# A change to a kernel

A Trainium2 kernel in raw Bass. Each change is traced through the code before it is run; then its result is given, and at the end why.

## The kernel

This version passes the check below. Lines that stand in the diff are not repeated here, as marked.

~~~python
from contextlib import ExitStack
import concourse.bass as bass
from concourse import mybir
F32 = mybir.dt.float32
F32R = mybir.dt.float32r
ALU = mybir.AluOpType
ACT = mybir.ActivationFunctionType
AX_X = mybir.AxisListType.X
P = 128
HEADS = 16
EPS = 1e-8
CLAMP = 256.0
DMA = 16
def build(nc, xT, condT, wT, affT, aff_b, lin_b, block_ones, token_mask, head_diag, dim_eye, outT):
    F, NT = xT.shape
    SD, B = condT.shape
    HD = F // HEADS
    KB = F // P
    SB = SD // P
    HR = P // HD
    T = 256
    N = NT // T
    PER_BATCH = NT // B // T
    TB = T // HR
    TG = P // HEADS
    NG = T // TG
    GJ = NG // HR
    NC = HEADS + HD
    SU = NG // GJ
    PB = 512 // P
    NPB = GJ // PB
    W = TB // HR
    DEPTH = 4
    NX1 = DEPTH + 1
    NLB = 3
    GAIN = (float(SD) ** -0.5, 1.0, 1.0)
    SCALE = float(HD) ** -0.5
    L0, K, O = range(3)
    assert HR == 4 and TG == 8 and GJ * NC <= 512 and NG * HEADS == 512 and W == 2 * GJ
    xT_v = xT.rearrange("(k p) t -> p k t", p=P)
    outT_v = outT.rearrange("(k p) t -> p k t", p=P)
    with ExitStack() as ctx:
        def sb(name, shape, dt=F32):
            return ctx.enter_context(nc.sbuf_tensor(name, [P] + shape, dt))
        def ps(name, shape):
            return ctx.enter_context(nc.psum_tensor(name, [P] + shape, F32))
        def sem(name):
            return ctx.enter_context(nc.semaphore(name))
        w_hi = [sb(f"w_hi{l}", [KB, F], F32R) for l in range(3)]
        w_lo = [sb(f"w_lo{l}", [KB, F], F32R) for l in range(3)]
        style = [sb(f"style{l}", [KB, B]) for l in range(3)]
        style_sq = [sb(f"style_sq{l}", [KB, B]) for l in range(3)]
        demod = [sb(f"demod{l}", [KB, B]) for l in range(3)]
        norm = [sb(f"norm{l}", [KB, B]) for l in range(3)]
        affb_sb = [sb(f"affb{l}", [KB]) for l in range(3)]
        bias_sb = [sb(f"bias{l}", [KB]) for l in range(3)]
        cond_sb = sb("cond", [SB, B])
        ones_f = sb("ones_f", [P])
        ones_r = sb("ones_r", [P], F32R)
        tok_mask = sb("tok_mask", [TG])
        diag = sb("diag", [HEADS])
        eye = sb("eye", [HD])
        x_sb = sb("x", [2, KB, T])
        x1_sb = sb("x1", [NX1, KB, T])
        x_hi, x_lo = sb("x_hi", [KB, T], F32R), sb("x_lo", [KB, T], F32R)
        x1_hi, x1_lo = sb("x1_hi", [KB, T], F32R), sb("x1_lo", [KB, T], F32R)
        kx_sb = sb("kx", [2, KB, T])
        k_rhs = sb("k_rhs", [NC, TB])
        k_bd = sb("k_bd", [HR * HEADS, TB])
        sv_sb = sb("sv", [2, NG, NC])
        mx = sb("mx", [NG])
        mx_hi, mx_lo = sb("mx_hi", [NG], F32R), sb("mx_lo", [NG], F32R)
        md_hi, md_lo = sb("md_hi", [NG, HEADS], F32R), sb("md_lo", [NG, HEADS], F32R)
        ex = sb("ex", [NG, HEADS])
        ex_hi, ex_lo = sb("ex_hi", [NG, HEADS], F32R), sb("ex_lo", [NG, HEADS], F32R)
        rcp = sb("rcp", [NG, HEADS])
        err = sb("err", [NG, HEADS])
        prob = sb("prob", [NG, HEADS])
        p_bd = sb("p_bd", [NG, TG, HEADS])
        y_sb = sb("y", [HEADS, HR, W])
        yr_sb = sb("yr", [KB, T])
        y_hi, y_lo = sb("y_hi", [2, KB, T], F32R), sb("y_lo", [2, KB, T], F32R)
        o_sb = sb("o", [2, KB, T])
        def halves(t, a, b, n=2):
            names = [f"d{d}" for d in range(len(t.shape) - 1)]
            flat = t.rearrange(f"p {' '.join(names)} -> p ({' '.join(names)})")
            return [flat[:, h * a * b:(h + 1) * a * b].rearrange("p (a b) -> p a b", a=a) for h in range(n)]
        aff_v = [halves(t, SB, F, 1)[0] for t in (o_sb[:, 0], y_sb[:, :, :, :], yr_sb[:, :, :])]
        w_raw = halves(p_bd[:, :, :, :], KB, F) + halves(sv_sb[:, :, :, :], KB, F, 1)
        w_sq = halves(k_bd[:, :, :], KB, F, 1) + halves(x1_sb[:, 1:NX1], KB, F)
        lin_ps = ps("lin_ps", [NLB, 512])
# ... lines 92 to 98 stand in the diff
        st_o = [sem(f"st_o{i}") for i in range(2)]
# ... lines 100 to 140 stand in the diff
            def load_x(c):
                if c >= 2:
                    sp.wait_ge(v_x1, 2 * (c - 1))
                sp.dma_start(x_sb[:, c % 2], xT_v[:, :, c * T:(c + 1) * T]).then_inc(ld_x[c % 2], DMA)
# ... lines 145 to 183 stand in the diff
        @block.tensor
        def _(pe):
            operands = {L0: (x_hi, x_lo), K: (x1_hi, x1_lo)}
# ... lines 187 to 204 stand in the diff
            def styles(l):
                pe.wait_ge(ld_first, DMA * FIRST)
                if l:
                    pe.wait_ge(ld_small, DMA * SMALL)
                    pe.wait_ge(v_style, l)
                for m in range(KB):
                    for s in range(SB):
                        mm = pe.matmul(y_ps[:, 0, (l * KB + m) * B:(l * KB + m + 1) * B],
                                       aff_v[l][:, s, m * P:(m + 1) * P], cond_sb[:, s, :],
                                       start=(s == 0), stop=(s == SB - 1))
                mm.then_inc(pe_style, 1)
# ... lines 216 to 222 stand in the diff
                for m in range(KB):
                    for k in range(KB):
                        mm = pe.matmul(y_ps[:, 1, (l * KB + m) * B:(l * KB + m + 1) * B],
# ... lines 226 to 244 stand in the diff
                    mm = pe.matmul(cd_ps[:, :], ones_r[:, :], r[:, :, :].rearrange("p g h -> p (g h)"),
                                   start=(r is hi), stop=(r is lo))
# ... lines 247 to 252 stand in the diff
                    if q % PB == 0 and c:
                        pe.wait_ge(a_y, NPB * (c - 1) + q // PB + 1)
                    for j in range(HR):
                        grp = j * GJ + q
                        mm = pe.matmul(y_ps[HD * j:HD * (j + 1), q // PB, (q % PB) * P:(q % PB + 1) * P],
                                       sv_sb[:, c % 2, grp, HEADS:NC],
# ... lines 259 to 285 stand in the diff
                act.wait_ge(pe_lin, done(l, c, m))
                b = c // PER_BATCH
                src = lin_ps[:, block_no[(l, c, m)] % NLB, 0:T]
                if l == O:
                    src = src.rearrange("p (j b w) -> p j b w", j=HR, b=HR)
                act.activation(out, src, ACT.Identity, bias=bias_sb[l][:, m:m + 1],
                               scale=demod[l][:, m, b:b + 1]).then_inc(a_lin, 1)
            def hi_part(l, c, h, out, src, raised):
                b = c // PER_BATCH
                for k in range(h * KB // 2, (h + 1) * KB // 2):
                    a = act.activation(out[:, k], src[:, k], ACT.Copy, scale=style[l][:, k, b:b + 1])
                a.then_inc(raised, 1)
            def x_hi_of(c, h):
                act.wait_ge(ld_x[c % 2], DMA * (c // 2 + 1))
# ... lines 300 to 336 stand in the diff
            def guess_reciprocal(c):
                act.wait_ge(pe_d, c + 1)
                act.activation(rcp[:], cd_ps[:, :].rearrange("p (g h) -> p g h", h=HEADS), ACT.Ln).then_inc(a_ln, 1)
                act.wait_ge(a_ln, c + 1)
                act.activation(rcp[:], rcp[:], ACT.Exp, scale=-1.0).then_inc(a_rcp, 1)
            def x1_hi_of(c, h):
                if c and h == 0:
                    act.wait_ge(pe_lin, done(K, c - 1, KB - 1))
                act.wait_ge(v_x1, 2 * c + h + 1)
# ... lines 346 to 351 stand in the diff
            def evacuate_scores(c, j):
# ... lines 353 to 359 stand in the diff
                               s_ps[:, j % 2, 0:GJ * NC].rearrange("p (g n) -> p g n", n=NC),
                               ACT.Copy).then_inc(a_sv, 1)
# ... lines 362 to 367 stand in the diff
                               ACT.Copy).then_inc(a_y, 1)
# ... lines 369 to 413 stand in the diff
                b = c // PER_BATCH
                dve.wait_ge(made, 2 * c + h + 1)
                for k in range(h * KB // 2, (h + 1) * KB // 2):
                    v = dve.scalar_tensor_tensor(out=out[:, k], in0=src[:, k], scalar=style[l][:, k, b:b + 1],
                                                 in1=hi[:, k], op0=ALU.mult, op1=ALU.subtract)
                v.then_inc(raised, 1)
            def x_lo_of(c, h):
                lo_part(L0, c, h, x_lo, x_sb[:, c % 2], x_hi, a_xhi, v_xlo)
            def x1_lo_of(c, h):
                lo_part(K, c, h, x1_lo, x1_sb[:, c % NX1], x1_hi, a_x1hi, v_x1lo)
            def y_lo_of(c, h):
                lo_part(O, c, h, y_lo[:, c % 2], yr_sb, y_hi[:, c % 2], a_yhi, v_ylo)
            def style_of(l):
                dve.wait_ge(pe_style, l + 1)
                dve.scalar_tensor_tensor(
                    out=style[l][:], in0=y_ps[:, 0, l * KB * B:(l + 1) * KB * B].rearrange("p (k b) -> p k b", b=B),
                    scalar=GAIN[l], in1=affb_sb[l][:].unsqueeze(2).to_broadcast([P, KB, B]),
# ... lines 431 to 470 stand in the diff
                dve.tensor_scalar(x1h, x1h, CLAMP, -CLAMP, ALU.min, ALU.max).then_inc(v_clip, 1)
                dve.wait_ge(v_clip, 2 * c + h + 1)
                dve.tensor_tensor(x1h, x1h, x_sb[:, c % 2, h * half:(h + 1) * half], ALU.add).then_inc(v_x1, 1)
            def maxima(c):
                dve.wait_ge(a_sv, SU * (c + 1))
                dve.tensor_reduce(out=mx[:], in_=sv_sb[:, c % 2, :, 0:HEADS], axis=AX_X,
                                  op=ALU.max).then_inc(v_max, 1)
                dve.wait_ge(v_max, c + 1)
                dve.tensor_copy(mx_hi[:], mx[:]).then_inc(v_mhi, 1)
                dve.wait_ge(v_mhi, c + 1)
                dve.tensor_tensor(mx_lo[:], mx[:], mx_hi[:], ALU.subtract).then_inc(v_mlo, 1)
                dve.wait_ge(v_mlo, c + 1)
                for src, dst in ((mx_hi, md_hi), (mx_lo, md_lo)):
                    v = dve.tensor_tensor(dst[:], src[:].unsqueeze(2).to_broadcast([P, NG, HEADS]),
                                          diag[:].unsqueeze(1).to_broadcast([P, NG, HEADS]), ALU.mult)
                v.then_inc(v_diag, 1)
            def finish(c, h):
                oh = o_sb[:, c % 2, h * half:(h + 1) * half]
                dve.wait_ge(a_lin, done(O, c, (h + 1) * half - 1))
                dve.tensor_tensor(oh, oh, x1_sb[:, c % NX1, h * half:(h + 1) * half], ALU.add).then_inc(v_out, 1)
            half = KB // 2
            def refine_reciprocal(c):
                dve.wait_ge(a_rcp, c + 1)
                dve.tensor_tensor(err[:], rcp[:], cd_ps[:, :].rearrange("p (g h) -> p g h", h=HEADS),
                                  ALU.mult).then_inc(v_err, 1)
                dve.wait_ge(v_err, c + 1)
                dve.scalar_tensor_tensor(out=rcp[:], in0=err[:], scalar=2.0, in1=rcp[:],
                                         op0=ALU.subtract, op1=ALU.mult).then_inc(v_rcp, 1)
                dve.wait_ge(v_rcp, c + 1)
                dve.scalar_tensor_tensor(out=prob[:], in0=rcp[:], scalar=-1.0, in1=ex[:],
                                         op0=ALU.mult, op1=ALU.mult).then_inc(v_prob, 1)
# ... lines 502 to 508 stand in the diff
                dve.wait_ge(pe_c, c + 1)
                dve.tensor_tensor(ex[:], sv_sb[:, c % 2, :, 0:HEADS],
                                  cd_ps[:, :].rearrange("p (g h) -> p g h", h=HEADS),
                                  ALU.subtract).then_inc(v_sub, 1)
            def split_exponentials(c):
                dve.wait_ge(a_exp, c + 1)
                dve.tensor_copy(ex_hi[:], ex[:]).then_inc(v_ehi, 1)
                dve.wait_ge(v_ehi, c + 1)
# ... lines 517 to 542 stand in the diff
           ("L1_cond_o_w", "L1_cond_o_aff_w", "L1_cond_o_aff_b", "L1_cond_o_b"))
def kernel(**inputs):
    import numpy as np
    import concourse.bacc as bacc
    from concourse.bass_utils import run_bass_kernel_spmd
    x = np.asarray(inputs["x"])
    B, L, F = x.shape
    part = np.arange(P)
    cols = lambda v: np.ascontiguousarray(np.asarray(v).reshape(F // P, P).T)
    turned = lambda a: np.ascontiguousarray(np.asarray(a).T)
    arrays = {"xT": turned(x.reshape(B * L, F)), "condT": turned(inputs["cond_512"])}
    for l, (w, aw, ab, b) in enumerate(_LAYERS):
        arrays[f"wT{l}"], arrays[f"affT{l}"] = turned(inputs[w]), turned(inputs[aw])
        arrays[f"aff_b{l}"], arrays[f"lin_b{l}"] = cols(inputs[ab]), cols(inputs[b])
    HD = F // HEADS
    arrays["block_ones"] = (part[:, None] // HEADS == part[None, :] // HEADS).astype(np.float32)
    arrays["token_mask"] = (part[:, None] // HEADS == np.arange(P // HEADS)[None, :]).astype(np.float32)
    arrays["head_diag"] = (part[:, None] % HEADS == np.arange(HEADS)[None, :]).astype(np.float32)
    arrays["dim_eye"] = (part[:, None] % HD == np.arange(HD)[None, :]).astype(np.float32)
    nc = bacc.Bacc("TRN2", target_bir_lowering=False, num_devices=1)
    d = {n: nc.dram_tensor(n, a.shape, mybir.dt.from_np(a.dtype), kind="ExternalInput").ap() for n, a in arrays.items()}
    outT = nc.dram_tensor("outT", (F, B * L), F32, kind="ExternalOutput").ap()
    three = lambda n: [d[f"{n}{l}"] for l in range(3)]
    build(nc, d["xT"], d["condT"], three("wT"), three("affT"), three("aff_b"), three("lin_b"),
          d["block_ones"], d["token_mask"], d["head_diag"], d["dim_eye"], outT)
    r = run_bass_kernel_spmd(nc, [arrays], core_ids=[0])
    return np.ascontiguousarray(r.results[0]["outT"].T).reshape(B, L, F)
~~~

## The check

Each version is built for the chip and then run in the instruction-level simulator with its race detector on. The run must end, and the outputs must be finite and agree with the reference within bounds. A version can fail by a data race, a semaphore race, a deadlock, NaN or inf, wrong values, a read of memory that it has not written, or a refusal by the build. The simulator fills memory that was never written with NaN and refuses most reads of bytes that still belong to an earlier tile.

## Change 1, to the kernel above

~~~diff
--- before.py
+++ after.py
@@ -92,7 +92,7 @@
         s_ps = ps("s_ps", [2, 512])
         cd_ps = ps("cd_ps", [512])
         y_ps = ps("y_ps", [NPB, 512])
-        ld_const = [sem(f"ld_const{l}") for l in range(3)]
+        ld_w = [[sem(f"ld_w{l}_{h}") for h in range(2)] for l in range(3)]
         ld_first, ld_small = sem("ld_first"), sem("ld_small")
         ld_x = [sem(f"ld_x{i}") for i in range(2)]
         ld_kbd = sem("ld_kbd")
@@ -100,41 +100,67 @@
         g_zero = sem("g_zero")
         v_eye = sem("v_eye")
         pe_style, v_style = sem("pe_style"), sem("v_style")
-        v_ssq, v_wsq, g_wsq = sem("v_ssq"), sem("v_wsq"), sem("g_wsq")
+        v_ssq, a_wsq, g_wsq = sem("v_ssq"), sem("a_wsq"), sem("g_wsq")
         pe_norm, v_norm, a_norm, v_demod = sem("pe_norm"), sem("v_norm"), sem("a_norm"), sem("v_demod")
         a_whi, v_wlo, a_ones = sem("a_whi"), sem("v_wlo"), sem("a_ones")
         pe_lin, a_lin = sem("pe_lin"), sem("a_lin")
         a_xhi, v_xlo = sem("a_xhi"), sem("v_xlo")
         v_clip, v_x1 = sem("v_clip"), sem("v_x1")
         a_x1hi, v_x1lo = sem("a_x1hi"), sem("v_x1lo")
-        a_krhs = sem("a_krhs")
+        a_krhs, v_krhs = sem("a_krhs"), sem("v_krhs")
         pe_s, a_sv = sem("pe_s"), sem("a_sv")
         v_max, v_mhi, v_mlo, v_diag = sem("v_max"), sem("v_mhi"), sem("v_mlo"), sem("v_diag")
         pe_c, v_sub, a_exp = sem("pe_c"), sem("v_sub"), sem("a_exp")
         v_ehi, v_elo, pe_d = sem("v_ehi"), sem("v_elo"), sem("pe_d")
         a_ln, a_rcp, v_err, v_rcp = sem("a_ln"), sem("a_rcp"), sem("v_err"), sem("v_rcp")
-        v_prob, v_pbd = sem("v_prob"), sem("v_pbd")
-        pe_pv, a_y, v_yr = sem("pe_pv"), sem("a_y"), sem("v_yr")
+        v_prob, v_pbd, a_pbd = sem("v_prob"), sem("v_pbd"), sem("a_pbd")
+        pe_pv, a_y, v_yr, a_yr = sem("pe_pv"), sem("a_y"), sem("v_yr"), sem("a_yr")
         a_yhi, v_ylo = sem("a_yhi"), sem("v_ylo")
         v_out = sem("v_out")
+        def blocks(l, c, ms=range(KB)):
+            return [("lin", l, c, m) for m in ms] if c >= 0 else []
+        def score_units(c, js=range(SU)):
+            return [("scores", c, j) for j in js] if c >= 0 else []
+        def one(step, c):
+            return [(step, c)] if c >= 0 else []
         def pe_steps(i):
-            def blocks(l, c):
-                return [("lin", l, c, m) for m in range(KB)] if 0 <= c < N else []
-            def one(step, c):
-                return [(step, c)] if 0 <= c < N else []
-            l0, k, h = blocks(L0, i), blocks(K, i), KB // 2
-            o = blocks(O, i - 4)
-            return (l0[:h] + one("max", i - 2) + l0[h:] + [("setup", K)] * (i == 0) + [("setup", O)] * (i == 1)
-                    + o[:1] + one("sum", i - 2) + o[1:] + k
-                    + one("scores", i - 1) + one("pv", i - 2))
+            if i == 0:
+                return (blocks(L0, 0, [0]) + [("norms", L0)] + blocks(L0, 0, [1, 2]) + [("styles", K)]
+                        + blocks(L0, 0, [3]) + [("norms", K), ("styles", O)] + blocks(K, 0))
+            if i == 1:
+                return blocks(L0, 1) + [("norms", O)] + blocks(K, 1) + score_units(0)
+            if i < DEPTH:
+                return (blocks(L0, i, [0, 1]) + one("max", i - 2) + blocks(L0, i, [2, 3]) + one("sum", i - 2)
+                        + score_units(i - 1) + blocks(K, i) + one("pv", i - 2))
+            return (blocks(L0, i, [0, 1]) + one("max", i - 2) + blocks(L0, i, [2, 3]) + blocks(O, i - 4, [0, 1])
+                    + one("sum", i - 2) + blocks(O, i - 4, [2, 3]) + blocks(K, i) + score_units(i - 1)
+                    + one("pv", i - 2))
+        last = N - 1
+        SHARED = N - 3
+        pe_program = one("styles", L0) + [step for i in range(N) for step in pe_steps(i)]
+        pe_program += (
+            blocks(O, last - 3, [0]) + one("max", last - 1) + blocks(O, last - 3, [1])
+            + score_units(last, [0, 1]) + one("sum", last - 1) + score_units(last, [2, 3])
+            + blocks(O, last - 3, [2, 3]) + one("max", last) + one("pv", last - 1)
+            + blocks(O, last - 2, [0]) + one("sum", last) + blocks(O, last - 2, [1, 2, 3])
+            + blocks(O, last - 1, [0]) + one("pv", last) + blocks(O, last - 1, [1, 2, 3]) + blocks(O, last))
         block_no = {}
-        ITER = N + DEPTH
-        for i in range(ITER):
-            for step in pe_steps(i):
-                if step[0] == "lin":
-                    block_no[step[1:]] = len(block_no)
+        for step in pe_program:
+            if step[0] == "lin":
+                block_no[step[1:]] = len(block_no)
         def done(l, c, m):
             return block_no[(l, c, m)] + 1
+        def heads_to_partitions(copy, j):
+            y_v = y_sb[:, :, :, :].rearrange("p h b w -> p h (b w)")
+            for hr in range(HR):
+                inst = copy(yr_sb[HD * hr:HD * (hr + 1), :, j * TB:(j + 1) * TB], y_v[HD * j:HD * (j + 1), hr::HR, :])
+            return inst
+        def kx_to_block(copy, c, part):
+            tb, h = part // 2, part % 2
+            for hr in range(h * HR // 2, (h + 1) * HR // 2):
+                inst = copy(k_rhs[HD * tb:HD * (tb + 1), hr:HEADS:HR, :],
+                            kx_sb[HD * hr:HD * (hr + 1), c % 2, :, tb * TB:(tb + 1) * TB])
+            return inst
         block = ctx.enter_context(nc.Block())
         @block.sync
         def _(sp):
@@ -145,39 +171,60 @@
             def load_affine(l, landed):
                 sp.dma_start(aff_v[l], affT[l].rearrange("(s p) f -> p s f", p=P)).then_inc(landed, DMA)
                 sp.dma_start(affb_sb[l][:], aff_b[l]).then_inc(landed, DMA)
+            def load_weights(l, h):
+                ks = slice(h * KB // 2, (h + 1) * KB // 2)
+                sp.dma_start(w_raw[l][:, ks], wT[l].rearrange("(k p) f -> p k f", p=P)[:, ks]).then_inc(
+                    ld_w[l][h], DMA)
+            def spread_k(c):
+                if c == 0:
+                    sp.wait_ge(g_zero, 1)
+                else:
+                    sp.wait_ge(pe_s, SU * c)
+                for tb in range(HR):
+                    if c == last and tb >= HR // 2:
+                        sp.wait_ge(v_krhs, 2 * (tb + 1) - HR)
+                    else:
+                        sp.wait_ge(a_krhs, 2 * (HR * c + tb + 1))
+                    sp.dma_start(k_bd[HD * tb:HD * (tb + 1), tb * HEADS:(tb + 1) * HEADS, :],
+                                 k_rhs[HD * tb:HD * (tb + 1), 0:HEADS, :]).then_inc(ld_kbd, DMA)
+            def store(c, h, parts):
+                ks = slice(h * KB // parts, (h + 1) * KB // parts)
+                sp.wait_ge(v_out, 2 * c + 2 * (h + 1) // parts)
+                sp.dma_start(outT_v[:, ks, c * T:(c + 1) * T], o_sb[:, c % 2, ks]).then_inc(st_o[c % 2], DMA)
             sp.dma_start(cond_sb[:], condT.rearrange("(s p) b -> p s b", p=P)).then_inc(ld_first, DMA)
             load_affine(L0, ld_first)
             load_x(0)
-            for l in (K, O):
-                sp.dma_start(w_raw[l], wT[l].rearrange("(k p) f -> p k f", p=P)).then_inc(ld_const[l], DMA)
-                load_affine(l, ld_small)
+            load_weights(L0, 0)
+            load_weights(L0, 1)
+            load_affine(K, ld_small)
+            load_weights(K, 0)
+            load_weights(K, 1)
             for l in range(3):
                 sp.dma_start(bias_sb[l][:], lin_b[l]).then_inc(ld_small, DMA)
+            load_affine(O, ld_small)
             for src, dst in [(block_ones, ones_f), (token_mask, tok_mask), (head_diag, diag), (dim_eye, eye)]:
                 sp.dma_start(dst[:], src).then_inc(ld_small, DMA)
-            for i in range(ITER):
+            load_weights(O, 0)
+            load_weights(O, 1)
+            for i in range(N):
                 if i + 1 < N:
                     load_x(i + 1)
-                c = i - 1
-                if 0 <= c < N:
-                    if c == 0:
-                        sp.wait_ge(g_zero, 1)
-                    else:
-                        sp.wait_ge(pe_s, SU * c)
-                    for tb in range(HR):
-                        sp.wait_ge(a_krhs, 2 * (HR * c + tb + 1))
-                        sp.dma_start(k_bd[HD * tb:HD * (tb + 1), tb * HEADS:(tb + 1) * HEADS, :],
-                                     k_rhs[HD * tb:HD * (tb + 1), 0:HEADS, :]).then_inc(ld_kbd, DMA)
-                c = i - 4
-                if 0 <= c < N:
-                    sp.wait_ge(v_out, 2 * (c + 1))
-                    sp.dma_start(outT_v[:, :, c * T:(c + 1) * T], o_sb[:, c % 2]).then_inc(st_o[c % 2], DMA)
+                if i >= 1:
+                    spread_k(i - 1)
+                if i >= DEPTH:
+                    store(i - 4, 0, 1)
+            spread_k(last)
+            for c in range(N - DEPTH, last):
+                store(c, 0, 1)
+            for h in range(2):
+                store(last, h, 2)
             for b in range(2):
-                sp.wait_ge(st_o[b], DMA * len(range(b, N, 2)))
+                sp.wait_ge(st_o[b], DMA * (len(range(b, N, 2)) + (b == last % 2)))
         @block.gpsimd
         def _(pool):
             for l in (K, O):
-                pool.wait_ge(ld_const[l], DMA)
+                for h in range(2):
+                    pool.wait_ge(ld_w[l][h], DMA)
                 pool.tensor_tensor(w_sq[l], w_raw[l], w_raw[l], ALU.mult).then_inc(g_wsq, 1)
             pool.wait_ge(pe_norm, 1)
             pool.memset(k_bd[:, :, :], 0.0).then_inc(g_zero, 1)
@@ -187,18 +234,19 @@
             split = {L0: (a_xhi, v_xlo), K: (a_x1hi, v_x1lo), O: (a_yhi, v_ylo)}
             def linear(l, c, m):
                 n = block_no[(l, c, m)]
-                if m == 0:
-                    pe.wait_ge(split[l][0], 2 * (c + 1))
-                    pe.wait_ge(split[l][1], 2 * (c + 1))
-                    if c == 0:
-                        pe.wait_ge(a_whi, l + 1)
-                        pe.wait_ge(v_wlo, l + 1)
                 if n >= NLB:
                     pe.wait_ge(a_lin, n - NLB + 1)
                 hi, lo = (y_hi[:, c % 2], y_lo[:, c % 2]) if l == O else operands[l]
                 passes = [(k, w, r) for k in range(KB)
                           for w, r in ((w_hi[l], hi), (w_hi[l], lo), (w_lo[l], hi))]
                 for q, (k, w, r) in enumerate(passes):
+                    if m == 0 and q in (0, len(passes) // 2):
+                        h = int(q > 0)
+                        pe.wait_ge(split[l][0], 2 * c + h + 1)
+                        pe.wait_ge(split[l][1], 2 * c + h + 1)
+                        if c == 0:
+                            pe.wait_ge(a_whi, 2 * l + h + 1)
+                            pe.wait_ge(v_wlo, 2 * l + h + 1)
                     mm = pe.matmul(lin_ps[:, n % NLB, 0:T], w[:, k, m * P:(m + 1) * P], r[:, k, :],
                                    start=(q == 0), stop=(q == len(passes) - 1))
                 mm.then_inc(pe_lin, 1)
@@ -216,7 +264,7 @@
             def norms(l):
                 pe.wait_ge(v_ssq, l + 1)
                 if l == L0:
-                    pe.wait_ge(v_wsq, 1)
+                    pe.wait_ge(a_wsq, 1)
                 else:
                     pe.wait_ge(g_wsq, l)
                     pe.wait_ge(v_norm, l)
@@ -226,19 +274,19 @@
                                        w_sq[l][:, k, m * P:(m + 1) * P], style_sq[l][:, k, :],
                                        start=(k == 0), stop=(k == KB - 1))
                 mm.then_inc(pe_norm, 1)
-            def scores(c):
-                pe.wait_ge(ld_kbd, DMA * HR * (c + 1))
-                if c == 0:
-                    pe.wait_ge(v_eye, 1)
-                for j in range(SU):
-                    if SU * c + j >= 2:
-                        pe.wait_ge(a_sv, SU * c + j - 1)
-                    for q in range(GJ):
-                        for u in range(2):
-                            g = j * W + 2 * q + u
-                            mm = pe.matmul(s_ps[64 * u:64 * u + 64, j % 2, q * NC:(q + 1) * NC],
-                                           k_bd[:, :, g], k_rhs[:, :, g], start=True, stop=True)
-                    mm.then_inc(pe_s, 1)
+            def scores(c, j):
+                if j == 0:
+                    pe.wait_ge(ld_kbd, DMA * HR * (c + 1))
+                    if c == 0:
+                        pe.wait_ge(v_eye, 1)
+                if SU * c + j >= 2:
+                    pe.wait_ge(a_sv, SU * c + j - 1)
+                for q in range(GJ):
+                    for u in range(2):
+                        g = j * W + 2 * q + u
+                        mm = pe.matmul(s_ps[64 * u:64 * u + 64, j % 2, q * NC:(q + 1) * NC],
+                                       k_bd[:, :, g], k_rhs[:, :, g], start=True, stop=True)
+                mm.then_inc(pe_s, 1)
             def over_token(c, ready, hi, lo, raised):
                 pe.wait_ge(ready, c + 1)
                 for r in (hi, lo):
@@ -247,6 +295,8 @@
                 mm.then_inc(raised, 1)
             def pv(c):
                 pe.wait_ge(v_pbd, c + 1)
+                if c >= SHARED:
+                    pe.wait_ge(a_pbd, c - SHARED + 1)
                 if c == 0:
                     pe.wait_ge(v_norm, 3)
                 for q in range(GJ):
@@ -259,27 +309,18 @@
                                        p_bd[:, grp].rearrange("p t h -> p (t h)"), start=True, stop=True)
                     if q % PB == PB - 1:
                         mm.then_inc(pe_pv, 1)
-            styles(L0)
-            norms(L0)
-            for i in range(ITER):
-                for step in pe_steps(i):
-                    if step[0] == "lin":
-                        linear(*step[1:])
-                    elif step[0] == "setup":
-                        styles(step[1])
-                        norms(step[1])
-                    elif step[0] == "pv":
-                        pv(step[1])
-                    elif step[0] == "scores":
-                        scores(step[1])
-                    elif step[0] == "max":
-                        if step[1] == 0:
-                            pe.wait_ge(a_ones, 1)
-                        else:
-                            pe.wait_ge(v_err, step[1])
-                        over_token(step[1], v_diag, md_hi, md_lo, pe_c)
-                    else:
-                        over_token(step[1], v_elo, ex_hi, ex_lo, pe_d)
+            def maxima_over_token(c):
+                if c == 0:
+                    pe.wait_ge(a_ones, 1)
+                else:
+                    pe.wait_ge(v_err, c)
+                over_token(c, v_diag, md_hi, md_lo, pe_c)
+            def sums_over_token(c):
+                over_token(c, v_elo, ex_hi, ex_lo, pe_d)
+            stages = {"lin": linear, "styles": styles, "norms": norms, "scores": scores, "pv": pv,
+                      "max": maxima_over_token, "sum": sums_over_token}
+            for stage, *args in pe_program:
+                stages[stage](*args)
         @block.scalar
         def _(act):
             def evacuate(l, c, m, out):
@@ -300,37 +341,37 @@
                 if c:
                     act.wait_ge(pe_lin, done(L0, c - 1, KB - 1))
                 hi_part(L0, c, h, x_hi, x_sb[:, c % 2], a_xhi)
-            def layer_setup(l):
-                act.wait_ge(ld_const[l], DMA)
-                act.activation(w_hi[l][:], w_raw[l], ACT.Copy).then_inc(a_whi, 1)
+            def weights_hi(l, h):
+                ks = slice(h * KB // 2, (h + 1) * KB // 2)
+                act.wait_ge(ld_w[l][h], DMA)
+                act.activation(w_hi[l][:, ks], w_raw[l][:, ks], ACT.Copy).then_inc(a_whi, 1)
             def roots(l):
                 act.wait_ge(v_norm, l + 1)
                 act.activation(norm[l][:], norm[l][:], ACT.Sqrt).then_inc(a_norm, 1)
             def copy_k(c, part):
-                tb, h = part // 2, part % 2
                 if part == 0:
                     act.wait_ge(a_lin, done(K, c, KB - 1))
                     if c:
                         act.wait_ge(pe_s, SU * c)
-                for hr in range(h * HR // 2, (h + 1) * HR // 2):
-                    a = act.activation(k_rhs[HD * tb:HD * (tb + 1), hr:HEADS:HR, :],
-                                       kx_sb[HD * hr:HD * (hr + 1), c % 2, :, tb * TB:(tb + 1) * TB], ACT.Copy)
-                a.then_inc(a_krhs, 1)
-            act.dma_start(w_raw[0], wT[0].rearrange("(k p) f -> p k f", p=P)).then_inc(ld_const[0], DMA)
-            layer_setup(L0)
+                kx_to_block(act.copy, c, part).then_inc(a_krhs, 1)
             act.wait_ge(v_style, 1)
             x_hi_of(0, 0)
+            weights_hi(L0, 0)
             x_hi_of(0, 1)
+            weights_hi(L0, 1)
+            act.activation(w_sq[L0], w_raw[L0], ACT.Square).then_inc(a_wsq, 1)
+            weights_hi(K, 0)
             roots(L0)
-            layer_setup(K)
+            weights_hi(K, 1)
             act.wait_ge(ld_small, DMA * SMALL)
             act.activation(ones_r[:], ones_f[:], ACT.Copy).then_inc(a_ones, 1)
             act.wait_ge(v_demod, 1)
             def roots_of_k(_):
                 roots(K)
                 act.wait_ge(v_demod, 2)
+            def weights_hi_of_o(_, h):
+                weights_hi(O, h)
             def roots_of_o(_):
-                layer_setup(O)
                 roots(O)
                 act.preload_act_table_set("natural_log_exp_and_others")
                 act.wait_ge(v_demod, 3)
@@ -346,6 +387,8 @@
                 hi_part(K, c, h, x1_hi, x1_sb[:, c % NX1], a_x1hi)
             def y_hi_of(c, h):
                 act.wait_ge(v_yr, c + 1)
+                if c >= SHARED:
+                    act.wait_ge(a_yr, c - SHARED + 1)
                 if c >= 2:
                     act.wait_ge(pe_lin, done(O, c - 2, KB - 1))
                 hi_part(O, c, h, y_hi[:, c % 2], yr_sb, a_yhi)
@@ -353,7 +396,7 @@
                 if c >= 2 and j == 0:
                     act.wait_ge(pe_pv, NPB * (c - 1))
                 if c == 0 and j == 0:
-                    act.wait_ge(v_wlo, 3)
+                    act.wait_ge(v_wlo, 6)
                     act.wait_ge(g_wsq, 2)
                 act.wait_ge(pe_s, SU * c + j + 1)
                 act.activation(sv_sb[:, c % 2, j * GJ:(j + 1) * GJ, :],
@@ -362,6 +405,8 @@
             def evacuate_y(c, k):
                 if c and k == 0:
                     act.wait_ge(v_yr, c)
+                    if c > SHARED:
+                        act.wait_ge(a_yr, c - SHARED)
                 act.wait_ge(pe_pv, NPB * c + k + 1)
                 act.activation(y_sb[:, :, :, k * 2 * PB:(k + 1) * 2 * PB].rearrange("p h b w -> p w b h"),
                                y_ps[:, k, :].rearrange("p (w b h) -> p w b h", b=HR, h=HEADS),
@@ -369,45 +414,85 @@
             def exponentials(c):
                 act.wait_ge(v_sub, c + 1)
                 act.activation(ex[:], ex[:], ACT.Exp, scale=SCALE).then_inc(a_exp, 1)
-            for i in range(ITER):
+            def spread_some(c):
+                act.wait_ge(v_prob, c + 1)
+                act.wait_ge(pe_pv, NPB * c)
+                for t in range(TG // 2, TG):
+                    a = act.activation(p_bd[:, :, t, :], prob[:], ACT.Copy, scale=tok_mask[:, t:t + 1])
+                a.then_inc(a_pbd, 1)
+            def copy_some_y(c):
+                act.wait_ge(a_y, NPB * (c + 1))
+                act.wait_ge(a_yhi, 2 * c)
+                act.wait_ge(v_ylo, 2 * c)
+                a = None
+                for j in range(HR // 2, HR):
+                    a = heads_to_partitions(act.copy, j)
+                a.then_inc(a_yr, 1)
+            def l0_out(c, m):
+                if m == 0 and c >= NX1:
+                    act.wait_ge(v_out, 2 * (c - DEPTH))
+                if m == 0 and c in (1, 3):
+                    act.wait_ge(pe_norm, 2 if c == 1 else 3)
+                evacuate(L0, c, m, x1_sb[:, c % NX1, m])
+            def k_out(c, m):
+                if m == 0 and c >= 2:
+                    act.wait_ge(a_krhs, 2 * HR * (c - 1))
+                evacuate(K, c, m, kx_sb[:, c % 2, m])
+            def o_out(c, m):
+                if m == 0 and c >= 2:
+                    act.wait_ge(st_o[c % 2], DMA * (c // 2))
+                evacuate(O, c, m, o_sb[:, c % 2, m].rearrange("p (b j w) -> p j b w", b=HR, j=HR))
+            def act_steps(i):
                 c0, c1, c2, c3, c4 = range(i, i - 5, -1)
-                if 5 <= i < N:
-                    act.wait_ge(v_out, 2 * (i - 4))
-                if i in (1, 3):
-                    act.wait_ge(pe_norm, 2 if i == 1 else 3)
-                def l0_out(c, m):
-                    evacuate(L0, c, m, x1_sb[:, c % NX1, m])
-                def k_out(c, m):
-                    if m == 0 and c >= 2:
-                        act.wait_ge(a_krhs, 2 * HR * (c - 1))
-                    evacuate(K, c, m, kx_sb[:, c % 2, m])
-                def o_out(c, m):
-                    if m == 0 and c >= 2:
-                        act.wait_ge(st_o[c % 2], DMA * (c // 2))
-                    evacuate(O, c, m, o_sb[:, c % 2, m].rearrange("p (b j w) -> p j b w", b=HR, j=HR))
+                if i == 0:
+                    return [(0, l0_out, 0), (0, l0_out, 1), (0, l0_out, 2), (0, l0_out, 3),
+                            (0, x1_hi_of, 0), (0, x1_hi_of, 1), (0, roots_of_k), (1, x_hi_of, 0), (1, x_hi_of, 1),
+                            (0, k_out, 0), (0, weights_hi_of_o, 0), (0, k_out, 1), (0, weights_hi_of_o, 1),
+                            (0, k_out, 2), (0, k_out, 3), (0, copy_k, 0), (0, copy_k, 1)]
+                if i == 1:
+                    return [(0, copy_k, 2), (1, l0_out, 0), (0, copy_k, 3), (0, copy_k, 4), (1, l0_out, 1),
+                            (0, copy_k, 5), (0, copy_k, 6), (1, l0_out, 2), (0, copy_k, 7), (1, l0_out, 3),
+                            (1, x1_hi_of, 0), (1, x1_hi_of, 1), (0, roots_of_o), (2, x_hi_of, 0), (1, k_out, 0),
+                            (2, x_hi_of, 1), (1, k_out, 1), (1, k_out, 2), (1, k_out, 3)] + [
+                            (0, evacuate_scores, j) for j in range(SU)] + [(1, copy_k, 0), (1, copy_k, 1)]
+                if i < DEPTH:
+                    return [
+                        (c1, copy_k, 2), (c0, l0_out, 0), (c1, copy_k, 3), (c1, copy_k, 4), (c0, l0_out, 1),
+                        (c1, copy_k, 5), (c1, copy_k, 6), (c0, l0_out, 2), (c2, exponentials), (c1, copy_k, 7),
+                        (c0, l0_out, 3), (c0, x1_hi_of, 0), (c0, x1_hi_of, 1), (c2, guess_reciprocal),
+                        (c1, evacuate_scores, 0), (i + 1, x_hi_of, 0), (c1, evacuate_scores, 1), (i + 1, x_hi_of, 1),
+                        (c1, evacuate_scores, 2), (c3, y_hi_of, 0), (c1, evacuate_scores, 3), (c3, y_hi_of, 1),
+                        (c0, k_out, 0), (c0, k_out, 1), (c0, k_out, 2), (c0, k_out, 3),
+                        (c2, evacuate_y, 0), (c0, copy_k, 0), (c2, evacuate_y, 1), (c0, copy_k, 1)]
                 order = [
-                    (c0, l0_out, 0), (c1, copy_k, 2), (c0, l0_out, 1), (c1, copy_k, 3), (c0, l0_out, 2),
-                    (c2, exponentials), (c0, l0_out, 3), (c0, x1_hi_of, 0),
-                    (c4, o_out, 0), (c0, x1_hi_of, 1), (c2, guess_reciprocal), (c4, o_out, 1),
-                    (c1, copy_k, 4), (c4, o_out, 2), (c1, copy_k, 5), (c4, o_out, 3), (c1, copy_k, 6),
-                    (0 - i, roots_of_k), (1 - i if i else -1, roots_of_o),
-                    (c0, k_out, 0), (c1, copy_k, 7), (c0, k_out, 1), (c0, k_out, 2), (c0, k_out, 3),
+                    (c0, l0_out, 0), (c1, copy_k, 2), (c1, copy_k, 3), (c0, l0_out, 1), (c1, copy_k, 4),
+                    (c0, l0_out, 2), (c2, exponentials), (c0, l0_out, 3), (c1, copy_k, 5), (c0, x1_hi_of, 0),
+                    (c4, o_out, 0), (c0, x1_hi_of, 1), (c4, o_out, 1), (c2, guess_reciprocal),
+                    (c1, copy_k, 6), (c4, o_out, 2), (c1, copy_k, 7), (c4, o_out, 3),
+                    (c0, k_out, 0), (c0, k_out, 1), (c0, k_out, 2), (c0, k_out, 3),
                     (i + 1, x_hi_of, 0), (c1, evacuate_scores, 0), (i + 1, x_hi_of, 1),
                     (c1, evacuate_scores, 1), (c3, y_hi_of, 0), (c1, evacuate_scores, 2), (c3, y_hi_of, 1),
                     (c1, evacuate_scores, 3), (c2, evacuate_y, 0), (c0, copy_k, 0), (c2, evacuate_y, 1),
                     (c0, copy_k, 1)]
-                if i == 0:
-                    at = order.index((c0, k_out, 0))
-                    order[at:at] = [(1, x_hi_of, 0), (1, x_hi_of, 1)]
-                    order = [o for n, o in enumerate(order) if n < at + 2 or o[1] is not x_hi_of]
-                if i >= N:
-                    order = [(c1, copy_k, p) for p in range(2, 2 * HR)] + [
-                        (c2, exponentials), (c4, o_out, 0), (c2, guess_reciprocal), (c4, o_out, 1), (c4, o_out, 2),
-                        (c4, o_out, 3), (c3, y_hi_of, 0), (c3, y_hi_of, 1)] + [
-                        (c1, evacuate_scores, j) for j in range(SU)] + [(c2, evacuate_y, 0), (c2, evacuate_y, 1)]
-                for c, step, *args in order:
-                    if 0 <= c < N:
-                        step(c, *args)
+                if i == last:
+                    order = order[:-4] + [(last, copy_k, part) for part in range(HR)] + [
+                        (c2, evacuate_y, 0), (c2, evacuate_y, 1)]
+                return order
+            act_tail = [
+                (last - 3, o_out, 0), (last - 1, exponentials), (last - 3, o_out, 1),
+                (last - 2, copy_some_y), (last, evacuate_scores, 0), (last - 2, y_hi_of, 0),
+                (last, evacuate_scores, 1), (last - 2, y_hi_of, 1), (last - 1, guess_reciprocal),
+                (last, evacuate_scores, 2), (last, evacuate_scores, 3), (last - 3, o_out, 2),
+                (last - 1, spread_some), (last - 3, o_out, 3), (last, exponentials),
+                (last - 1, evacuate_y, 0), (last - 1, evacuate_y, 1), (last - 2, o_out, 0), (last - 1, copy_some_y),
+                (last, guess_reciprocal), (last - 2, o_out, 1), (last - 1, y_hi_of, 0), (last - 1, y_hi_of, 1),
+                (last - 2, o_out, 2), (last - 2, o_out, 3), (last, spread_some), (last - 1, o_out, 0),
+                (last, evacuate_y, 0), (last, evacuate_y, 1), (last, copy_some_y), (last - 1, o_out, 1),
+                (last - 1, o_out, 2), (last, y_hi_of, 0), (last, y_hi_of, 1), (last - 1, o_out, 3),
+                (last, o_out, 0), (last, o_out, 1), (last, o_out, 2), (last, o_out, 3)]
+            for c, step, *args in [s for i in range(N) for s in act_steps(i)] + act_tail:
+                if 0 <= c < N:
+                    step(c, *args)
         @block.vector
         def _(dve):
             def lo_part(l, c, h, out, src, hi, made, raised):
@@ -431,40 +516,44 @@
                     op0=ALU.mult, op1=ALU.add).then_inc(v_style, 1)
                 dve.wait_ge(v_style, l + 1)
                 dve.tensor_tensor(style_sq[l][:], style[l][:], style[l][:], ALU.mult).then_inc(v_ssq, 1)
-            def weights_lo(l):
-                dve.wait_ge(a_whi, l + 1)
-                dve.tensor_tensor(w_lo[l][:], w_raw[l], w_hi[l][:], ALU.subtract).then_inc(v_wlo, 1)
+            def weights_lo(l, h):
+                ks = slice(h * KB // 2, (h + 1) * KB // 2)
+                dve.wait_ge(a_whi, 2 * l + h + 1)
+                dve.tensor_tensor(w_lo[l][:, ks], w_raw[l][:, ks], w_hi[l][:, ks], ALU.subtract).then_inc(v_wlo, 1)
             def demod_of(l):
                 dve.wait_ge(pe_norm, l + 1)
                 dve.tensor_scalar(norm[l][:], y_ps[:, 1, l * KB * B:(l + 1) * KB * B]
                                   .rearrange("p (k b) -> p k b", b=B), EPS, None, ALU.add).then_inc(v_norm, 1)
                 dve.wait_ge(a_norm, l + 1)
                 dve.reciprocal(demod[l][:], norm[l][:]).then_inc(v_demod, 1)
-            dve.wait_ge(ld_const[L0], DMA)
-            dve.tensor_tensor(w_sq[L0], w_raw[L0], w_raw[L0], ALU.mult).then_inc(v_wsq, 1)
             dve.wait_ge(ld_first, DMA * FIRST)
             style_of(L0)
-            weights_lo(L0)
             x_lo_of(0, 0)
+            weights_lo(L0, 0)
             x_lo_of(0, 1)
+            weights_lo(L0, 1)
+            weights_lo(K, 0)
             demod_of(L0)
-            weights_lo(K)
+            weights_lo(K, 1)
             dve.wait_ge(ld_small, DMA * SMALL)
+            style_of(K)
             dve.tensor_copy(k_rhs[:, HEADS:NC, :], eye[:].unsqueeze(2).to_broadcast([P, HD, TB])).then_inc(v_eye, 1)
-            style_of(K)
             def copy_y(c, h):
-                tiles = range(h * HR // 2, (h + 1) * HR // 2)
+                if h and c >= SHARED:
+                    return
                 dve.wait_ge(a_y, NPB * (c + 1))
                 if c:
                     dve.wait_ge(a_yhi, 2 * c)
                     dve.wait_ge(v_ylo, 2 * c)
-                y_v = y_sb[:, :, :, :].rearrange("p h b w -> p h (b w)")
-                for j in tiles:
-                    for hr in range(HR):
-                        v = dve.tensor_copy(yr_sb[HD * hr:HD * (hr + 1), :, j * TB:(j + 1) * TB],
-                                            y_v[HD * j:HD * (j + 1), hr::HR, :])
-                if HR - 1 in tiles:
+                for j in range(h * HR // 2, (h + 1) * HR // 2):
+                    v = heads_to_partitions(dve.tensor_copy, j)
+                if h or c >= SHARED:
                     v.then_inc(v_yr, 1)
+            def copy_k(c):
+                dve.wait_ge(a_lin, done(K, c, KB - 1))
+                dve.wait_ge(pe_s, SU * c)
+                for part in range(HR, 2 * HR):
+                    kx_to_block(dve.tensor_copy, c, part).then_inc(v_krhs, 1)
             def make_x1(c, h):
                 x1h = x1_sb[:, c % NX1, h * half:(h + 1) * half]
                 dve.wait_ge(a_lin, done(L0, c, (h + 1) * half - 1))
@@ -502,7 +591,7 @@
             def spread_probabilities(c):
                 dve.wait_ge(v_prob, c + 1)
                 dve.wait_ge(pe_pv, NPB * c)
-                for t in range(TG):
+                for t in range(TG if c < SHARED else TG // 2):
                     v = dve.tensor_scalar(p_bd[:, :, t, :], prob[:], tok_mask[:, t:t + 1], None, ALU.mult)
                 v.then_inc(v_pbd, 1)
             def subtract_maxima(c):
@@ -517,26 +606,35 @@
                 dve.tensor_tensor(ex_lo[:], ex[:], ex_hi[:], ALU.subtract).then_inc(v_elo, 1)
             def demod_of_k(_):
                 demod_of(K)
+            def weights_lo_of_o(_):
+                style_of(O)
+                weights_lo(O, 0)
+                weights_lo(O, 1)
             def demod_of_o(_):
-                style_of(O)
-                weights_lo(O)
                 demod_of(O)
-            for i in range(ITER):
+            def dve_steps(i):
                 c0, c1, c2, c3, c4 = range(i, i - 5, -1)
                 order = [
                     (c2, subtract_maxima), (c0, make_x1, 0), (c2, split_exponentials), (c0, make_x1, 1),
-                    (c3, copy_y, 0), (c0, x1_lo_of, 0), (c0, x1_lo_of, 1),
-                    (0 - i, demod_of_k), (1 - i if i else -1, demod_of_o),
+                    (c0, x1_lo_of, 0), (c3, copy_y, 0), (c0, x1_lo_of, 1),
+                    (0 - i, demod_of_k), (i - 1 if i < 2 else -1, demod_of_o),
                     (c2, refine_reciprocal), (c4, finish, 0), (c2, spread_probabilities), (c4, finish, 1),
-                    (c3, copy_y, 1), (i + 1, x_lo_of, 0), (i + 1, x_lo_of, 1),
+                    (c3, copy_y, 1), (i + 1, x_lo_of, 0), (i + 1, x_lo_of, 1), (0 - i, weights_lo_of_o),
                     (c3, y_lo_of, 0), (c3, y_lo_of, 1), (c1, maxima)]
-                if i >= N:
-                    order = [(c2, subtract_maxima), (c2, split_exponentials), (c3, copy_y, 0),
-                             (c2, refine_reciprocal), (c2, spread_probabilities), (c3, copy_y, 1),
-                             (c4, finish, 0), (c4, finish, 1), (c3, y_lo_of, 0), (c3, y_lo_of, 1), (c1, maxima)]
-                for c, step, *args in order:
-                    if 0 <= c < N:
-                        step(c, *args)
+                if i == last:
+                    order[-1:] = [(last, copy_k), (c1, maxima)]
+                return order
+            dve_tail = [
+                (last - 2, copy_y, 0), (last - 1, subtract_maxima), (last - 2, y_lo_of, 0), (last - 1, split_exponentials),
+                (last - 2, y_lo_of, 1), (last - 3, finish, 0), (last - 1, refine_reciprocal), (last, maxima),
+                (last - 1, spread_probabilities), (last - 3, finish, 1), (last, subtract_maxima),
+                (last, split_exponentials), (last - 1, copy_y, 0), (last, refine_reciprocal),
+                (last - 1, y_lo_of, 0), (last - 1, y_lo_of, 1), (last - 2, finish, 0), (last, spread_probabilities),
+                (last - 2, finish, 1), (last, copy_y, 0), (last, y_lo_of, 0), (last, y_lo_of, 1), (last - 1, finish, 0),
+                (last - 1, finish, 1), (last, finish, 0), (last, finish, 1)]
+            for c, step, *args in [s for i in range(N) for s in dve_steps(i)] + dve_tail:
+                if 0 <= c < N:
+                    step(c, *args)
 FIRST, SMALL = 3, 11
 _LAYERS = (("L0_cond_weight", "L0_cond_affine_w", "L0_cond_affine_b", "L0_cond_bias"),
            ("L1_cond_k_w", "L1_cond_k_aff_w", "L1_cond_k_aff_b", "L1_cond_k_b"),
~~~

### Trace

1. Hunks in order.
 - Semaphores: `ld_const` becomes `ld_w[l][h]`, `v_wsq` becomes `a_wsq`, and `v_krhs`, `a_pbd`, `a_yr` are new. The PE order becomes `pe_program`; `SHARED = N - 3` and helpers `heads_to_partitions`, `kx_to_block` appear.
 - SP: weights load in halves; `spread_k`, `store`; the last store is split in two.
 - Pool: two waits per layer on `ld_w`.
 - PE: `linear` waits per half; `norms(L0)` waits `a_wsq`; `scores` goes by unit; `pv` also waits `a_pbd`.
 - ACT: `weights_hi`, Square into `w_sq[L0]`, `spread_some` (p_bd), `copy_some_y` (yr_sb), new `act_steps` and `act_tail`.
 - DVE: `weights_lo` by half, half-width `copy_y` and `spread_probabilities` from `SHARED` on, `copy_k` for the last chunk, `dve_tail`.

2. Constants: the assertions give TG=8, NG=32, HD=32, F=512, KB=4, NC=48, GJ=8, SU=4, NPB=2. N is not printed, but the schedules assume at least five chunks; `last = N - 1`.

3. Weight halves. Do the counts agree with the order of increments? ACT raises `a_whi` in the order L0 0, L0 1, K 0, K 1, O 0, O 1. `linear` waits `2 * l + h + 1`, so K half 1 needs 4, the fourth. DVE raises `v_wlo` in the same order. There are 12 passes; the second wait is at q=6, which is k=2, the first block of half 1. `evacuate_scores(0, 0)` writes sv_sb, which holds `w_raw[2]`; it waits `v_wlo` 6 and `g_wsq` 2. Closed.

4. Small loads: 2 for K's affine, 3 biases, 2 for O's affine and 4 constants make 11 = `SMALL`. `ld_first` gets 3 = `FIRST`. Closed.

5. `w_sq[L0]` lies in k_bd and is now written by ACT. `weights_hi(L0, 0)` and `(L0, 1)` have already waited for both halves of the weights. PE reads after `a_wsq` 1, and Pool's memset waits `pe_norm` 1. Closed by `pool.wait_ge(pe_norm, 1)`.

6. Start-up order on PE: styles L0, L0 block 0, norms L0, blocks 1 and 2, styles K, block 3, norms K, styles O, K blocks. Can it stall? Block 0 needs `a_xhi`, `v_xlo`, `a_whi`, `v_wlo`; ACT and DVE supply these before their first waits on `pe_norm`. Block 3 (n=3) needs `a_lin` 1, from `l0_out(0, 0)`, after `v_demod` 1, after `pe_norm` 1, already issued. `styles(K)` needs `v_style` 1; `norms(K)` needs `v_ssq` 2, from `style_of(K)`, which needs only `pe_style` 2. `styles(O)` needs `v_style` 2. On DVE, `weights_lo_of_o` comes after `x_lo_of(1, 1)`, and ACT's `weights_hi_of_o` follows `k_out(0, 0)`, which does not depend on it. `demod_of_o` moves to i=1, matching `norms(O)` and `roots_of_o`. No cycle here.

7. A middle trip, i=2. PE: L0(2) blocks 16 and 17, max 0, blocks 18 and 19, sum 0, scores 1, K(2), pv 0. Block 19 needs `a_lin` 17, given by `l0_out(2, 0)`. `exponentials(0)` needs `v_sub` 1, from the max already issued. `guess_reciprocal(0)` needs `pe_d` 1, and `scores(1, j)` for j≥2 needs the evacuations that ACT does right after it. `spread_probabilities(0)` covers all eight tokens since 0 < `SHARED`, and `pv(0)` needs only `v_pbd`. No stall.

8. The shared `p_bd` work, from chunk `SHARED`. With `SHARED = N - 3` and `last = N - 1`, `SHARED` equals `last - 2`. DVE executes `range(TG if c < SHARED else TG // 2)`, so chunks last-2, last-1 and last get only tokens 0 to 3 from DVE. PE executes
 `if c >= SHARED: pe.wait_ge(a_pbd, c - SHARED + 1)`,
 so `pv(last - 2)`, `pv(last - 1)`, `pv(last)` want 1, 2, 3. Three increments are required. Which calls supply them? `a.then_inc(a_pbd, 1)` stands only in `spread_some`, once per call. `act_tail` calls it as `(last - 1, spread_some)` and `(last, spread_some)`. Does `act_steps(last)` hold a third? Its list is `order[:-4] + [(last, copy_k, part) ...] + [(c2, evacuate_y, 0), (c2, evacuate_y, 1)]`, and neither `order` nor the replacement contains `spread_some`. The function is new in this diff, so no unchanged line can call it. Two increments against three waits.

9. Where does the stall begin? `pv(last - 2)` is the closing step of `pe_steps(last)`, through `one("pv", i - 2)`. PE waits there for `a_pbd` 1. ACT, at the end of `act_steps(last)`, reaches `evacuate_y(last - 2, 0)`, which waits `pe_pv` at `NPB * (last - 2) + 1`; only `pv(last - 2)` raises that. ACT's first `spread_some` lies in `act_tail`, behind this wait. So PE waits on ACT and ACT on PE: a cycle. Even without the ACT order, `spread_some(last - 1)` needs `v_prob`, which needs the sum of chunk last-1, later on PE.

10. Could DVE or another engine free it? `a_pbd` has no other increment. DVE's `copy_y(last - 2, 0)` waits `a_y` for that chunk, also behind `evacuate_y`. No release exists.

11. The parallel `yr_sb` counts, for comparison: `copy_some_y` is called for last-2, last-1 and last, matching `a_yr` waits of 1, 2, 3 in `y_hi_of`. So the y sharing starts at last-2 consistently; only the p sharing lacks its first chunk.

12. Last-chunk K copy: ACT's parts 0 to 3 raise `a_krhs` for tb 0 and 1; DVE's four parts raise `v_krhs`. `spread_k(last)` waits `2 * (tb + 1) - HR`, which is 2 for tb=2 and 4 for tb=3. Both writers wait `pe_s` at SU·last, so the old k_rhs is free (ACT by its `part == 0` wait). Closed.

13. Final stores: `store(last, h, 2)` waits `v_out` at 2·last+1 and 2·last+2, and the closing count adds one for `b == last % 2`. Closed.

14. Reuse of `prob`: `refine_reciprocal(last)` waits `a_rcp`, raised after `spread_some(last - 1)` on ACT, which the Trainium skill describes as strict FIFO. Closed, though the run does not get that far.

15. Weighing: start-up, weight halves, k copy and stores hold. The cycle of steps 8 and 9 is certain on every schedule and is met at the end of trip `last`, before any read of the half-filled p_bd. The forecast is a hang, with PE on `a_pbd` and ACT on `pe_pv`.

Verdict before the run: it deadlocks (chance of passing: 2 in 100).

### Result

The version deadlocked.

~~~text
DeadlockException: Deadlock detected!
simulate(): machine quiescent with 7 timeline(s) still parked — deadlock:
  Core 0: PE waits for ACT, ACT waits for PE.
  Core 0: PE is stuck at I-9114 (EventSemaphore, just before kernel.py:307): a_pbd (Sem155) is 0 and must be >= 1. ACT I-12304 (Activation, kernel.py:421) would add 1, but comes 33 instructions after I-12253, where ACT is stuck; 1 more instruction would add to it.
  Core 0: ACT is stuck at I-12253 (Activation, kernel.py:411): pe_pv (Sem156) is 58 and must be >= 59. PE I-9130 (Matmult, kernel.py:307) would add 1, but comes 16 instructions after I-9114, where PE is stuck; 5 more instructions would add to it.
  Core 0: PL is stuck at I-15072 (EventSemaphore, just after kernel.py:230): barrier_Pool_Activation_PE_DVE_SP_gather (Sem96) is 0 and must be >= 4. ACT I-15063 (Drain, just after kernel.py:332) would add 1, but comes 95 instructions after I-12253, where ACT is stuck; 3 more instructions would add to it.
  Core 0: SP is stuck at I-479 (DMACopy, kernel.py:193): v_out (Sem162) is 56 and must be >= 58. DVE I-14970 (TensorTensor, kernel.py:579) would add 1, but comes 16 instructions after I-14948, where DVE is stuck; 7 more instructions would add to it.
  Core 0: DVE is stuck at I-14948 (EventSemaphore, just before kernel.py:156): a_y (Sem157) is 58 and must be >= 60. ACT I-12253 (Activation, kernel.py:411) would add 1, but ACT is stuck at it; 5 more instructions would add to it.
~~~

## Trying a fix

Steps 8 and 9 found it: with last-2 = 29, PE's `a_pbd` at 0 is the wait of `pv(29)`, and ACT's `pe_pv` 58 against 59 is `evacuate_y(29, 0)`. ACT owes `spread_some(last - 2)` before that evacuation, keeping the sharing from `SHARED`.

~~~diff
--- before.py
+++ after.py
@@ -476,5 +476,5 @@
                     (c0, copy_k, 1)]
                 if i == last:
-                    order = order[:-4] + [(last, copy_k, part) for part in range(HR)] + [
+                    order = order[:-4] + [(c2, spread_some)] + [(last, copy_k, part) for part in range(HR)] + [
                         (c2, evacuate_y, 0), (c2, evacuate_y, 1)]
                 return order
~~~

The call gives three increments for three waits. Its `v_prob` follows `guess_reciprocal(last - 2)`, already issued on ACT, and its `pe_pv` count comes from `pv(last - 3)`. `prob` is overwritten only after the next `a_rcp`, later on ACT. The two engines write disjoint tokens of `p_bd`. A new risk is ACT waiting for DVE earlier, but DVE needs nothing later from ACT to reach `v_prob`. A fault hidden in the tail remains possible, though its waits trace through. Chance of passing: 93 in 100.

The patched version passed the check.

The run confirms that one `spread_some` call for `last - 2`, ahead of `evacuate_y`, removes the deadlock and that the rest of the tail completes with outputs in bounds; it was not run on a chip. The patch cures the fault and gives up no part of the change: ACT still takes tokens 4 to 7 from `SHARED` on. ACT now waits for `v_prob` before its last-chunk `copy_k` parts, an order that a call placed just before `evacuate_y` would avoid.

## Why change 1 failed

The deciding rule comes from the code: a threshold on one engine must match the chunks for which the other engine does the work. Before the change DVE wrote all eight tokens of every chunk, and for `p_bd` the only wait of `pv` was on `v_pbd`, so no ACT step that writes `p_bd` was owed.

Neither version was run on a chip, but the waits of the failing version would never be met there either; the Trainium skill's page on debugging hangs lists unsatisfiable semaphore waits as a cause.

The trace in hindsight. The forecast was right. Steps 8 and 9 decided it, and the message also bears out step 10's DVE wait on `a_y`.

Step 6 is false in "which needs only `pe_style` 2". On DVE `style_of(K)` also stands behind `demod_of(L0)`, which waits `pe_norm` 1 and `a_norm` 1, and behind the wait on `ld_small`; `norms(K)` also waits `g_wsq` 1 and `v_norm` 1. The start-up conclusion holds, since the failing run stopped only in trip 31. Step 6 is also false in "`demod_of_o` moves to i=1": `(1 - i if i else -1, demod_of_o)` already ran it in trip 1, and what moved is `style_of(O)` and the low parts of O's weights, to trip 0.

Step 7 is false in "`pv(0)` needs only `v_pbd`": `pv` also executes `pe.wait_ge(v_norm, 3)` for chunk 0, which `demod_of_o` satisfies in DVE's trip 1, so its finding of no stall holds.

The failing run did not reach the final store of step 13 or the reuse of `prob` in step 14. The patched version ran through both and passed, and no second fault showed.

To carry over. When the tail of a pipeline splits work between two engines from a threshold chunk on, list the chunks for which the helper step is actually scheduled and match them against every wait and half-range that uses the threshold. Check separately each kind of shared work that uses one threshold.
